# A change to a kernel

A Trainium2 kernel in raw Bass. Each change is traced through the code before it is run; then its result is given, and at the end why.

## The inputs

From the reference program:

~~~python
kernel_name = 'mk_conv_preact_d2_conv_nchw256_r4_98800e'
~~~

The reference program's inputs, by name, type and shape:

~~~text
x: float32 [16, 64, 56, 56]
L0_conv_bn_gamma: float32 [64]
L0_conv_bn_beta: float32 [64]
L0_conv_bn_mean: float32 [64]
L0_conv_bn_var: float32 [64]
L0_conv_qk_w: float32 [128, 64]
L0_conv_v_w: float32 [64, 64]
L1_conv_w_out: float32 [64, 64]
L1_conv_b_out: float32 [64]
~~~

## The kernel

This version passes the check below. Parts that the changes do not touch are left out, as marked.

~~~python
from contextlib import ExitStack
import concourse.bass as bass
from concourse import mybir
F32 = mybir.dt.float32
ALU = mybir.AluOpType
ACT = mybir.ActivationFunctionType
AX_X = mybir.AxisListType.X
P = 128
B, C, H, W = 16, 64, 56, 56
HW = H * W
BP = B // 2
BANK = 512
WS = 7
NI = H // WS
S = WS * WS
SP = 64
ELT = 4 * S
UT = 2 * ELT
HEADS_R = 8
UNITS = BP * NI
VW = 48
# ... lines 22 to 27 stand in the diff
GR = H // RG
HR = GR + 2 * R
WP = W + 2 * R
HALO = HR * WP
RAW = HR * W
PIX = GR * W
LH = 8
HD = C // LH
NK = KS * KS
CH = HD // 2
TILE = CH * (GR + R) * (W + R)
HALF_PLANE = [(0, 0), (0, 1), (0, 2)] + [(dy, dx) for dy in (1, 2) for dx in range(-2, 3)]
# ... lines 40 to 46 left out
def segments(rows, cols):
    if rows * cols <= BANK:
# ... lines 49 to 64 left out
def tile_columns(task):
    if task[0] == "s":
        _, rows, _, cols = region(*HALF_PLANE[task[1]])
        return CH * rows * cols
    return CH * PIX
def span(eng, columns, instructions=1):
    return columns * RATES[eng][0] + instructions * RATES[eng][1]
MODEL = []
def plan(scores, values, soft_first=SOFT_STEPS, soft_last=0, norm_first=False, group=GROUP):
# ... lines 74 to 115 left out
    def vector_step(time, wait):
        if norms and (norms[0][0] <= time + 300 or wait):
            ready, step = norms.pop(0)
# ... lines 119 to 190 left out
    return sum(1 for w, _ in steps if w == who)
# ... lines 192 to 202 left out
def tiles_before(j, who):
    return before(j, lambda steps: count(steps, who))
# ... lines 205 to 210 left out
def build(nc, x, bn_gamma, bn_beta, bn_mean, bn_var, qk_w, v_w, w_out, b_out, out):
    x1_flat = nc.dram_tensor("x1_dram", (1, 2 * C * BP * HW + 2 * R * W), F32).ap()
    x1_dram = x1_flat[0:1, R * W:R * W + 2 * C * BP * HW].rearrange("o (p bp n) -> p (o bp) n", p=2 * C, bp=BP)
    attn_dram = nc.dram_tensor("attn_dram", (2, C, BP, RG, PIX), F32).ap()
    x_rows = x.rearrange("(bp b2) c h w -> (b2 c) bp (h w)", b2=2)
    out_rows = out.rearrange("(bp b2) c h w -> (b2 c) bp (h w)", b2=2)
    attn_rows = attn_dram.rearrange("b2 c bp rg n -> (b2 c) bp (rg n)")
    with ExitStack() as ctx:
        def sem(name):
            return ctx.enter_context(nc.semaphore(name))
        consts = ctx.enter_context(nc.sbuf_tensor("consts", [P, 2400], F32))
        arena = ctx.enter_context(nc.sbuf_tensor("arena", [P, 50400], F32))
        PS = ctx.enter_context(nc.psum_tensor("PS", [P, 8, BANK], F32))
        used = [0, 0]
# ... lines 225 to 228 left out
        def room(n):
            used[1] += n
            assert used[1] <= 50400, used[1]
            return arena[:, used[1] - n:used[1]]
        ident = const(P)
        pair_mean = const(P)
        head_mask = const(HEADS_R)
        w_nat = [const(P) for _ in range(4)]
        w_T_all = const(4 * P)
        w_T = [w_T_all[:, n * P:(n + 1) * P] for n in range(4)]
        wqk_T, wv_T, wout_T = w_T[0:2], w_T[2], w_T[3]
        par = const(5)
        bn_inv, bn_off = const(1), const(1)
        chunk_stats = const(UNITS * 6)
        mean_var = const(BP * 2).rearrange("p (b s) -> p b s", s=2)
        g_mean, g_dev, g_std = const(BP), const(BP), const(BP)
        g_pair = const(2 * BP)
        g_rstd, g_bias = g_pair[:, 0:BP], g_pair[:, BP:2 * BP]
# ... lines 247 to 249 left out
        pair_T = const(P)
        row_par = const(2 * C)
        no_rows = const(R * W)
        t_scale, t_bias, t_tmp = const(BP), const(BP), const(BP)
        xs = room(BP * HW).rearrange("p (b n) -> p b n", b=BP)
        tok = [room(UT) for _ in range(2)]
        qk_sb = [[room(UT + SP) for _ in range(2)] for _ in range(2)]
        v_ch = [room(2 * 4 * SP).rearrange("p (e r s) -> p e r s", e=2, r=4) for _ in range(2)]
        k_bd = [room(2 * HEADS_R * S).rearrange("p (r h s) -> p r h s", r=2, h=HEADS_R) for _ in range(4)]
        v_bd = [[room(16 * VW).rearrange("p (g n) -> p g n", n=VW) for _ in range(2)] for _ in range(2)]
        probs = [room(HEADS_R * SP).rearrange("p (h s) -> p h s", s=SP) for _ in range(4)]
        row_max = [room(HEADS_R) for _ in range(2)]
        probs_T = [room(4 * P).rearrange("p (j n) -> p j n", j=4) for _ in range(2)]
        rden = [room(HEADS_R) for _ in range(2)]
        o_tok = [room(2 * 2 * 2 * C).rearrange("p (e u b c) -> p e u b c", b=2, e=2, u=2) for _ in range(2)]
        res = [room(UT) for _ in range(2)]
        window_end = used[1]
# ... lines 267 to 274 stand in the diff
        smax = room(PIX)
        lsum = room(PIX)
# ... lines 277 to 285 stand in the diff
        masks_ready = sem("masks_ready")
        bufs_zeroed = sem("bufs_zeroed")
        w_transposed = sem("w_transposed")
        wT_ready = sem("wT_ready")
        st = sem("st")
        gn_in = sem("gn_in")
        gn_out = sem("gn_out")
        sq_in = sem("sq_in")
        sq_out = sem("sq_out")
        affine_ready = sem("affine_ready")
# ... lines 296 to 299 left out
        vtr_done = sem("vtr_done")
        vbd_ready = sem("vbd_ready")
# ... lines 302 to 311 left out
        x1_stats = sem("x1_stats")
        res_ready = sem("res_ready")
        added = sem("added")
        pair_ready = sem("pair_ready")
# ... lines 316 to 324 left out
        dprod = sem("dprod")
        dprod_used = sem("dprod_used")
        pprod = sem("pprod")
# ... lines 328 to 330 left out
        lmax_done = sem("lmax_done")
        lsub_done = sem("lsub_done")
        lexp_done = sem("lexp_done")
        lden_done = sem("lden_done")
# ... lines 335 to 344 stand in the diff
            first = arena[:, off:off + 1] if isinstance(u, int) else arena[:, bass.ds(off, 1)]
            return bass.AP(first.tensor, first.offset, [list(first.ap[0]), [1, NI], [NI * W, WS], [NI, WS]])
        def of_pair(t, u):
            return t[:, u // NI:u // NI + 1] if isinstance(u, int) else t[:, bass.ds(u // NI, 1)]
        def residue(buf, e, r):
            return buf[:, e * ELT + r:e * ELT + r + 4 * (SP - 1) + 1:4]
        def units(eng, unit, peel=1):
            for u in range(peel):
                unit(u, u % 2, u == 0, False)
            with eng.Fori(0, (UNITS - 1 - peel) // 2) as i:
                unit(peel + 2 * i, peel % 2, False, False)
                unit(peel + 1 + 2 * i, 1 - peel % 2, False, False)
            for u in range(peel + (UNITS - 1 - peel) // 2 * 2, UNITS):
                unit(u, u % 2, False, u == UNITS - 1)
        def heads(eng, iteration, looped=LH - 4):
# ... lines 360 to 364 left out
            for j in range(2 + looped, LH):
                iteration(j, j % 2, True, True, FULL if j + 1 < LH else LAST)
            iteration(LH, 0, False, True, ONLY_V)
        def multiply(eng, task, jp, buf):
            if task[0] == "s":
                _, t, a, _ = task
                dy, dx = HALF_PLANE[t]
                r0, rows, c0, cols = region(dy, dx)
                X = xh[jp][:, a * CH:(a + 1) * CH]
                tile = buf[:, 0:CH * rows * cols].rearrange("p (c h w) -> p c h w", c=CH, h=rows)
                return [(tile, X[:, :, r0:r0 + rows, c0:c0 + cols],
                         X[:, :, r0 + dy:r0 + dy + rows, c0 + dx:c0 + dx + cols])]
            _, half, ks = task
            X = xh[1 - jp][:, half * CH:(half + 1) * CH]
            ops = []
            for m, k in enumerate(ks):
                dst = dve_extra[m % 2] if m else buf[:, 0:CH * PIX]
                dy, dx = ALL_SHIFTS[k]
                weight = sc[1 - jp][:, k, :].rearrange("p (h w) -> p h w", w=W)
                ops.append((dst.rearrange("p (c h w) -> p c h w", c=CH, h=GR),
                            X[:, :, R + dy:R + dy + GR, R + dx:R + dx + W],
                            weight.unsqueeze(1).to_broadcast([P, CH, GR, W])))
# ... lines 387 to 389 left out
        def await_sums(eng, j, steps, match):
            last = last_tile(steps, match, ("dve", "pool"))
            who = steps[last][0]
            eng.wait_ge(dprod_used if who == "dve" else pprod_used,
                        tiles_before(j, who) + count(steps[:last + 1], who))
        def await_products(eng, j, steps, half):
            for who, made in (("dve", dprod), ("pool", pprod)):
                last = last_tile(steps, lambda t: t[:2] == ("v", half), (who,))
                eng.wait_ge(made, tiles_before(j, who) + count(steps[:last + 1], who))
        def await_operands(eng, j, task, seen):
            if task[0] == "s" and task[2] not in seen:
                seen.add(task[2])
                eng.wait_ge(xh_ready, 2 * j + task[2] + 1)
            if task[0] == "v" and "v" not in seen:
                seen.add("v")
# ... lines 405 to 412 stand in the diff
                sp.dma_start(w_nat[b2][:, rows], qk_w).then_inc(par_loaded, 16)
                sp.dma_start(w_nat[2][rows, rows], v_w).then_inc(par_loaded, 16)
# ... lines 415 to 420 stand in the diff
            for bp in range(BP):
                sp.wait_ge(added, NI * (bp + 1))
                sp.dma_start(x1_dram[:, bp, :], xs[:, bp, :]).then_inc(x1_stored, 16)
            sp.wait_ge(x1_stored, 16 * BP)
            sp.wait_ge(edges_stored, 32)
            def load_half(j, a):
                for b2 in range(2):
                    off = b2 * C * BP * HW + (j * HD + a * CH) * BP * HW
                    at = x1_flat[0:1, off:off + 1] if isinstance(j, int) else x1_flat[0:1, bass.ds(off, 1)]
                    src = bass.AP(at.tensor, at.offset, [[PIX, C], [BP * HW, CH], [1, RAW]])
                    sp.dma_start(raw[a][b2 * C:(b2 + 1) * C], src).then_inc(raw_loaded[a], 16)
            def store_half(j, a):
                for b2 in range(2):
                    c0 = j * HD + a * CH
                    dst = attn_dram[b2, c0:c0 + CH] if isinstance(j, int) else attn_dram[b2, bass.ds(c0, CH)]
                    sp.dma_start(dst.rearrange("c bp rg n -> (bp rg) c n"),
                                 o_loc[b2 * C:(b2 + 1) * C]).then_inc(o_stored, 16)
            for j in range(2):
                for a in range(2):
# ... lines 440 to 446 stand in the diff
                        store_half(j - 1, a)
                    if not isinstance(j, int) or j + 2 < LH:
                        sp.wait_ge(xh_ready, 2 * (j + 1) + a + 1)
# ... lines 450 to 467 stand in the diff
                i = nc.gpsimd.memset(w, 0.0)
            i.then_inc(w_zeroed, 1)
            nc.gpsimd.memset(ident, 0.0)
            nc.gpsimd.memset(pair_mean, 0.5)
# ... lines 472 to 476 left out
            nc.gpsimd.affine_select(out=ident, in_=ident, compare_op=ALU.not_equal, fill=1.0, base=0,
                                    pattern=[[-1, P]], channel_multiplier=1)
            groups = pair_mean.rearrange("p (j k) -> p j k", k=2)
            nc.gpsimd.affine_select(out=groups, in_=groups, compare_op=ALU.is_ge, fill=0.0, base=0,
                                    pattern=[[-2, C], [0, 2]], channel_multiplier=1)
            for n in range(2):
                nc.gpsimd.affine_select(out=row_sel[:, n * C:(n + 1) * C], in_=row_sel[:, n * C:(n + 1) * C],
                                        compare_op=ALU.is_ge, fill=0.0, base=RG * BP * n, pattern=[[1, C]],
# ... lines 485 to 492 left out
            for n in range(2):
                nc.gpsimd.affine_select(out=row_sel[:, n * C:(n + 1) * C], in_=row_sel[:, n * C:(n + 1) * C],
                                        compare_op=ALU.is_ge, fill=0.0, base=RG - 1 - RG * BP * n, pattern=[[-1, C]],
                                        channel_multiplier=RG)
            nc.gpsimd.affine_select(out=groups, in_=groups, compare_op=ALU.is_ge, fill=0.0, base=1,
# ... lines 498 to 501 left out
            for u in range(2):
# ... lines 503 to 505 left out
                nc.gpsimd.memset(v_ch[u], 0.0)
# ... lines 507 to 510 left out
            for u in range(2):
                for e in range(2):
                    nc.gpsimd.memset(v_bd[u][e][0:SP, :, 32:33], 1.0)
                    i = nc.gpsimd.memset(v_bd[u][e][SP:P, :, 33:34], 1.0)
            i.then_inc(bufs_zeroed, 1)
            def expand_keys(k, up):
                b2, e = k // 2, k % 2
                for r in range(2):
                    keys = residue(qk_sb[up][b2], e, 2 + r)[:, 0:S]
                    i = nc.gpsimd.tensor_tensor(k_bd[k][:, r], keys.unsqueeze(1).to_broadcast([P, HEADS_R, S]),
                                                head_mask.unsqueeze(2).to_broadcast([P, HEADS_R, S]), ALU.mult)
                i.then_inc(kbd_ready, 1)
            def add_residual(u, up):
                pool.wait_ge(res_ready, 2 * u + 2)
                v = unit_pixels(u)
                nc.gpsimd.tensor_tensor(v, v, res[up].rearrange("p (i a c) -> p i a c", i=NI, a=WS),
                                        ALU.add).then_inc(added, 1)
            def unit(u, up, first, last):
                for k in range(4):
# ... lines 530 to 533 left out
                    expand_keys(k, up)
                    if k == 1 and not (isinstance(u, int) and u < 2):
                        add_residual(u - 2, up)
            units(pool, unit, peel=2)
            add_residual(UNITS - 2, 0)
            add_residual(UNITS - 1, 1)
            pool.wait_ge(x1_stored, 16 * BP)
            for q in xh:
                nc.gpsimd.memset(q[:, :, :, 0:R], 0.0)
                i = nc.gpsimd.memset(q[:, :, :, R + W:WP], 0.0)
            i.then_inc(pads_zeroed, 1)
            pool.wait_ge(pads_zeroed, 1)
            def iteration(j, jp, do_s, do_v, steps):
                n, done = 0, tiles_before(j, "pool")
                seen = set()
                for who, task in steps:
# ... lines 550 to 552 left out
                    if not (isinstance(j, int) and j == 0 and n < SLOTS['pool']):
                        pool.wait_ge(pprod_used, done + n + 1 - SLOTS['pool'])
                    (o, a, b), = multiply(pool, task, jp, pool_ring[slot(jp, j, n, "pool")])
                    nc.gpsimd.tensor_tensor(o, a, b, ALU.mult).then_inc(pprod, 1)
                    n += 1
            heads(pool, iteration)
        @block.scalar
# ... lines 560 to 567 stand in the diff
                nc.scalar.activation(tok[up].rearrange("p (i a c) -> p i a c", i=NI, a=WS), unit_pixels(u),
                                     ACT.Identity, bias=of_pair(t_bias, u), scale=of_pair(t_scale, u)
                                     ).then_inc(tok_ready, 1)
            def copy_qk(u, up, b2):
                act.wait_ge(proj_done, 3 * u + b2 + 1)
                nc.scalar.activation(qk_sb[up][b2][:, 0:UT], PS[:, 0, 0:UT], ACT.Copy).then_inc(proj_copied, 1)
            def copy_v(u, up):
                act.wait_ge(proj_done, 3 * u + 3)
# ... lines 576 to 583 stand in the diff
                i.then_inc(vbd_ready, 1)
            def exponentials(n, k):
                act.wait_ge(sub_done, n + 1)
                nc.scalar.activation(probs[k][:, :, 0:S], probs[k][:, :, 0:S], ACT.Exp,
                                     scale=ATT_SCALE).then_inc(exp_done, 1)
            def copy_transposed(n, k, ready=True):
                act.wait_ge(pt_done, n + 1)
                if not (isinstance(n, int) and n < 2):
                    act.wait_ge(pv_done, n - 1)
                nc.scalar.activation(probs_T[k % 2].rearrange("p j n -> p (j n)"), PS[:, 4 + k % 2, :],
# ... lines 594 to 597 left out
            copy_v(0, 0)
            def unit(u, up, first, last):
                for k in range(4):
                    n = 4 * u + k
# ... lines 602 to 609 stand in the diff
                        elif k < 3:
# ... lines 611 to 620 stand in the diff
                    row_par[:, bass.ds(n * C + c, 1)]
            def normalise_half(j, jp, a):
                act.wait_ge(raw_loaded[a], 32 * (j + 1))
                for c in range(CH):
                    chan = j * HD + a * CH + c
                    i = nc.scalar.activation(xh[jp][:, a * CH + c, :, R:R + W],
# ... lines 627 to 630 left out
                for n, h in enumerate((0, R + GR)):
                    rows = xh[jp][:, a * CH:(a + 1) * CH, h:h + R, R:R + W]
                    i = nc.scalar.activation(rows, rows, ACT.Copy, scale=edge[:, n:n + 1])
                i.then_inc(xh_ready, 1)
            def copy_scores(j, jp, t, steps):
                await_sums(act, j, steps, lambda task: task[:2] == ("s", t))
                dy, dx = HALF_PLANE[t]
                r0, rows, c0, cols = region(dy, dx)
                segs = segments(rows, cols)
                for sy, sx, py, px in {(dy, dx, 0, 0), (-dy, -dx, -dy, -dx)}:
                    top, left = R + py - r0, R + px - c0
                    dst = sc[jp][:, slot_of(sy, sx), :].rearrange("p (h w) -> p h w", w=W)
                    for s, (a, b) in enumerate(segs):
# ... lines 644 to 646 left out
                        src = PS[:, 2 * (t % 2) + s, 0:(b - a) * cols].rearrange("p (h w) -> p h w", w=cols)
# ... lines 648 to 650 left out
            def iteration(j, jp, do_s, do_v, steps):
                if not do_s:
                    return
                if isinstance(j, int) and j == 0:
# ... lines 655 to 657 left out
                else:
                    act.wait_ge(dprod, tiles_before(j, "dve"))
                    act.wait_ge(pprod, tiles_before(j, "pool"))
                for kind, task in steps:
                    if kind == "copy":
                        copy_scores(j, jp, task, steps)
                    elif kind == "exp":
                        offset, m = task
                        act.wait_ge(lsub_done, SUB_PARTS * (j - offset) + m + 1)
                        v = sc[(jp + offset) % 2][:, m * KS:(m + 1) * KS, :].rearrange("p k n -> p (k n)")
                        nc.scalar.activation(v, v, ACT.Exp).then_inc(lexp_done, 1)
                    elif kind == "pixels" and not (isinstance(j, int) and j + 1 >= LH):
# ... lines 670 to 672 left out
        @block.vector
        def _(dve):
            steps = [0]
            def step(i):
# ... lines 677 to 698 stand in the diff
            dve.wait_ge(w_transposed, 1)
            nc.vector.tensor_copy(w_T_all, PS[:, 1, :]).then_inc(wT_ready, 1)
            dve.wait_ge(sq_out, 1)
            step(nc.vector.reciprocal(bn_off, bn_inv))
# ... lines 703 to 719 stand in the diff
                dve.wait_ge(s_done, n + 1)
                nc.vector.tensor_reduce(row_max[k % 2], bank, AX_X, ALU.max).then_inc(max_done, 1)
                dve.wait_ge(max_done, n + 1)
                if not (isinstance(n, int) and n < 4):
                    dve.wait_ge(pt_done, n - 3)
                nc.vector.tensor_tensor(probs[k][:, :, 0:S], bank,
                                        row_max[k % 2].unsqueeze(2).to_broadcast([P, HEADS_R, S]),
                                        ALU.subtract).then_inc(sub_done, 1)
            def normalise(n, k, up):
                b2, e = k // 2, k % 2
                rd = rden[k % 2].rearrange("p (j q) -> p j q", q=2)
                o = PS[:, 6, 0:8 * VW].rearrange("p (j r n) -> p j r n", j=4, r=2)
                dve.wait_ge(pv_done, n + 1)
                nc.vector.reciprocal(rd, o[:, :, 0, 32:34]).then_inc(rden_done, 1)
                dve.wait_ge(rden_done, n + 1)
                for r in range(2):
                    rows = slice(r * SP, (r + 1) * SP)
                    dst = o_tok[up][rows, e, :, b2, :].rearrange("p q (j d) -> p j q d", j=4)
                    i = nc.vector.tensor_tensor(dst, o[rows, :, r, 0:32].rearrange("p j (q d) -> p j q d", q=2),
                                                rd[rows].unsqueeze(3).to_broadcast([SP, 4, 2, 16]), ALU.mult)
                i.then_inc(norm_done, 1)
            def order_tokens(u, up):
                dve.wait_ge(ot_done, u + 1)
                if not (isinstance(u, int) and u < 2):
                    dve.wait_ge(added, u - 1)
                for e in range(2):
                    src = PS[:, 7, e * 2 * P:(e + 1) * 2 * P].rearrange("p (h r s) -> p h r s", h=2, r=2)[:, :, :, 0:S]
                    dst = res[up][:, e * ELT:(e + 1) * ELT].rearrange("p (s r h) -> p h r s", r=2, h=2)
                    nc.vector.tensor_copy(dst, src).then_inc(res_ready, 1)
            def unit(u, up, first, last):
                for k in range(4):
                    n = 4 * u + k
                    subtract_max(n, k)
                    if not (first and k < 2):
                        normalise(n - 2, (k - 2) % 4, up if k >= 2 else 1 - up)
                    if k == 3 and not first:
# ... lines 756 to 765 stand in the diff
            for u in range(UNITS - 3, UNITS):
# ... lines 767 to 773 stand in the diff
            nc.vector.tensor_copy(row_par, PS[:, 2, 0:2 * C]).then_inc(row_par_ready, 1)
            dve.wait_ge(pads_zeroed, 1)
            def norm_half(j, jp, a):
                if not (isinstance(j, int) and j == 0 and a == 0):
                    dve.wait_ge(o_stored, 64 * j + 32 * a)
                nc.vector.tensor_tensor(o_loc, PS[:, 4:8, 0:PIX],
                                        lden[jp].unsqueeze(1).to_broadcast([P, CH, PIX]),
                                        ALU.mult).then_inc(out_norm, 1)
            def softmax_step(j, jp, m):
                w = PIX // MAX_PARTS
                if m < MAX_PARTS:
                    if m == 0:
                        dve.wait_ge(sc_copied, S_TILES * (j + 1))
                    nc.vector.tensor_reduce(smax[:, m * w:(m + 1) * w],
                                            sc[jp][:, :, m * w:(m + 1) * w].rearrange("p k n -> p n k"),
# ... lines 789 to 791 left out
                if m < SUB_PARTS:
                    if m == 0:
                        dve.wait_ge(lmax_done, MAX_PARTS * (j + 1))
                    v = sc[jp][:, m * KS:(m + 1) * KS, :]
                    nc.vector.tensor_tensor(v, v, smax.unsqueeze(1).to_broadcast([P, KS, PIX]),
                                            ALU.subtract).then_inc(lsub_done, 1)
                    return
                m -= SUB_PARTS
                if m < MAX_PARTS:
                    if m == 0:
                        dve.wait_ge(lexp_done, SUB_PARTS * (j + 1))
                    nc.vector.tensor_reduce(lsum[:, m * w:(m + 1) * w],
                                            sc[jp][:, :, m * w:(m + 1) * w].rearrange("p k n -> p n k"),
                                            AX_X, ALU.add).then_inc(lsum_done, 1)
                    return
                dve.wait_ge(lsum_done, MAX_PARTS * (j + 1))
                nc.vector.reciprocal(lden[jp], lsum).then_inc(lden_done, 1)
            def iteration(j, jp, do_s, do_v, steps):
# ... lines 810 to 812 left out
                for who, task in steps:
                    if who == "norm":
# ... lines 815 to 818 left out
                        else:
                            dve.wait_ge(dprod_used, tiles_before(j, "dve"))
                            dve.wait_ge(pprod_used, tiles_before(j, "pool"))
# ... lines 822 to 832 left out
                    if task[0] == "s":
                        _, rows, _, cols = region(*HALF_PLANE[task[1]])
                        w = CH // 2 * rows * cols
                        nc.vector.tensor_tensor(*ops[0], ALU.mult).then_inc(dlink, 1)
                        linked += 1
                        dve.wait_ge(dlink, linked)
                        nc.vector.tensor_tensor(buf[:, 0:w], buf[:, 0:w], buf[:, w:2 * w], ALU.add).then_inc(dprod, 1)
                    elif len(ops) == 1:
                        nc.vector.tensor_tensor(*ops[0], ALU.mult).then_inc(dprod, 1)
                    else:
                        total = buf[:, 0:CH * PIX]
                        nc.vector.tensor_tensor(*ops[0], ALU.mult).then_inc(dlink, 1)
                        dve.wait_ge(dprod, done + n)
                        nc.vector.tensor_tensor(*ops[1], ALU.mult).then_inc(dlink, 1)
                        linked += 2
                        summed = linked
                        for m in range(1, len(ops)):
                            if m + 1 < len(ops):
                                if m > 1:
                                    dve.wait_ge(dlink, summed)
                                nc.vector.tensor_tensor(*ops[m + 1], ALU.mult).then_inc(dlink, 1)
                                linked += 1
                            dve.wait_ge(dlink, summed)
                            i = nc.vector.tensor_tensor(total, total, dve_extra[m % 2], ALU.add)
                            if m + 1 < len(ops):
                                i.then_inc(dlink, 1)
                                linked += 1
                                summed = linked
                            else:
                                i.then_inc(dprod, 1)
# ... lines 863 to 878 stand in the diff
            pe.wait_ge(par_loaded, 16 * 16)
# ... lines 880 to 891 stand in the diff
                if not (isinstance(u, int) and u == 0 and b2 == 0):
                    pe.wait_ge(proj_copied, 3 * u + b2)
                nc.tensor.matmul(PS[:, 0, 0:UT], wqk_T[b2], tok[up], start=True, stop=True).then_inc(proj_done, 1)
# ... lines 895 to 907 stand in the diff
                pe.wait_ge(kbd_ready, n + 1)
                if not (isinstance(n, int) and n < 2):
                    pe.wait_ge(sub_done, n - 1)
                for r in range(2):
                    dst = PS[r * SP:(r + 1) * SP, 2 + k % 2, :].rearrange("p (h s) -> p h s", s=SP)[:, :, 0:S]
                    i = nc.tensor.matmul(dst, residue(qk_sb[up][b2], e, r), k_bd[k][:, r], start=True, stop=True)
                i.then_inc(s_done, 1)
            def transpose_probs(n, k):
                pe.wait_ge(exp_done, n + 1)
                if not (isinstance(n, int) and n < 2):
                    pe.wait_ge(pt_copied, n - 1)
                for j in range(4):
                    i = nc.tensor.transpose(PS[:, 4 + k % 2, j * P:(j + 1) * P],
                                            probs[k][:, 2 * j:2 * j + 2, :].rearrange("p h s -> p (h s)"), ident)
                i.then_inc(pt_done, 1)
            def weigh_values(n, k, up, vbd):
                b2, e = k // 2, k % 2
                pe.wait_ge(pt_copied, n + 1)
                pe.wait_ge(vbd_ready, vbd)
                if not (isinstance(n, int) and n == 0):
                    pe.wait_ge(norm_done, n)
                for j in range(4):
                    g = b2 * 4 + j
                    i = nc.tensor.matmul(PS[:, 6, 2 * VW * j:2 * VW * (j + 1)], probs_T[k % 2][:, j, :],
                                         v_bd[up][e][:, g:g + 9:8, :], start=True, stop=True)
                i.then_inc(pv_done, 1)
            def transpose_output(u, up):
                pe.wait_ge(norm_done, 4 * u + 4)
                if not (isinstance(u, int) and u == 0):
                    pe.wait_ge(res_ready, 2 * u)
                for e in range(2):
                    for h in range(2):
                        q = 2 * e + h
                        i = nc.tensor.transpose(PS[:, 7, q * P:(q + 1) * P], o_tok[up][:, e, h].rearrange("p b c -> p (b c)"), ident)
                i.then_inc(ot_done, 1)
            for b2 in range(2):
                project_qk(0, 0, b2)
            project_v(0, 0)
            def unit(u, up, first, last):
# ... lines 947 to 954 stand in the diff
                        m = (k - 2) % 4
                        weigh_values(n - 2, m, up if k >= 2 else 1 - up,
                                     2 * u + m % 2 + 1 - (0 if k >= 2 else 2))
                    if not last:
                        if k in (1, 2):
                            project_qk(u + 1, 1 - up, k - 1)
                        elif k == 3:
# ... lines 962 to 973 stand in the diff
            for n in range(2):
                for b2 in range(2):
                    i = nc.tensor.matmul(PS[b2 * C:(b2 + 1) * C, 2, n * C:(n + 1) * C], row_sel[0:2 * BP, n * C:(n + 1) * C],
                                         pair_T[0:2 * BP, b2 * C:(b2 + 1) * C], start=True, stop=True)
            i.then_inc(sel_done, 1)
            def iteration(j, jp, do_s, do_v, steps):
                made = {"dve": tiles_before(j, "dve"), "pool": tiles_before(j, "pool")}
                n = {"dve": 0, "pool": 0}
                tiles = [step for step in steps if step[0] in ("dve", "pool")]
                sums = {}
                for _, task in tiles:
                    sums.setdefault(task[:2], []).append(task)
                for who, task in tiles:
                    first, last = task == sums[task[:2]][0], task == sums[task[:2]][-1]
                    ring, ready, used_up = (dve_ring, dprod, dprod_used) if who == "dve" else \
                        (pool_ring, pprod, pprod_used)
# ... lines 990 to 992 left out
                    if task[0] == "s":
                        _, t, a, folded = task
                        chans = CH // 2 if folded else CH
                        _, rows, _, cols = region(*HALF_PLANE[t])
                        if first and not (isinstance(j, int) and j == 0 and t < 2):
                            pe.wait_ge(sc_copied, S_TILES * j + copies_until(steps, t - 2))
                        for c in range(chans):
                            for s, (lo, hi) in enumerate(segments(rows, cols)):
                                i = nc.tensor.matmul(
                                    PS[:, 2 * (t % 2) + s, 0:(hi - lo) * cols], ident,
                                    buf[:, (c * rows + lo) * cols:(c * rows + hi) * cols],
                                    start=(first and c == 0), stop=(last and c == chans - 1))
                        i.then_inc(used_up, 1)
                    else:
                        _, half, ks = task
                        if first and not (isinstance(j, int) and j == 1 and half == 0):
                            pe.wait_ge(out_norm, 2 * (j - 1) + half)
                        for c in range(CH):
                            i = nc.tensor.matmul(PS[:, 4 + c, 0:PIX], ident, buf[:, c * PIX:(c + 1) * PIX],
                                                 start=first, stop=last)
# ... lines 1013 to 1024 stand in the diff
        "L0_conv_v_w", "L1_conv_w_out", "L1_conv_b_out"]
def kernel(**inputs):
    import numpy as _np
# ... lines 1028 to 1032 left out
    for name in _INS:
        a = _np.ascontiguousarray(inputs[name])
        arrays[f"in_{name}_dram"] = a
        args.append(nc.dram_tensor(f"in_{name}_dram", a.shape, _mybir.dt.from_np(a.dtype), kind="ExternalInput").ap())
    args.append(nc.dram_tensor("out_dram", (B, C, H, W), _mybir.dt.float32, kind="ExternalOutput").ap())
# ... lines 1038 to 1040 left out
~~~

## The check

Each version is built for the chip and then run in the instruction-level simulator with its race detector on. The run must end, and the outputs must be finite and agree with the reference within bounds. A version can fail by a data race, a semaphore race, a deadlock, NaN or inf, wrong values, a read of memory that it has not written, or a refusal by the build. The simulator fills memory that was never written with NaN and refuses most reads of bytes that still belong to an earlier tile.

## Change 1, to the kernel above

~~~diff
--- before.py
+++ after.py
@@ -22,6 +22,14 @@
 ATT_SCALE = 16 ** -0.5
 BN_EPS = 1e-6
 GN_EPS = 1e-5
+CHUNKS = 7
+STATS_UNIT = 6
+STATS_OF = [range(CHUNKS + (BP - 1) * CHUNKS * q // (4 * STATS_UNIT), CHUNKS + (BP - 1) * CHUNKS * (q + 1) // (4 * STATS_UNIT))
+            for q in range(4 * STATS_UNIT)]
+TV = 1
+PV = 1
+PEEL = STATS_UNIT + 1
+PAIRS_OF_TURN = [slice(0, 1), slice(1, BP), slice(0, BP)]
 KS = 5
 R = 2
 RG = 8
@@ -267,8 +275,11 @@
         assert used[1] <= 50400
         used[1] = 0
         raw = [room(CH * RAW).rearrange("p (c n) -> p c n", c=CH) for _ in range(2)]
-        xh = [room(HD * HALO).rearrange("p (c h w) -> p c h w", c=HD, h=HR) for _ in range(2)]
-        sc = [room(NK * PIX).rearrange("p (k n) -> p k n", k=NK) for _ in range(2)]
+        xh, sc = [], []
+        for _ in range(2):
+            xh.append(room(HD * HALO).rearrange("p (c h w) -> p c h w", c=HD, h=HR))
+            sc.append(room(NK * PIX).rearrange("p (k n) -> p k n", k=NK))
+        early_pairs = (used[1] - HD * HALO - NK * PIX) // HW
         dve_ring = [room(TILE) for _ in range(SLOTS['dve'])]
         dve_extra = [room(CH * PIX) for _ in range(2)]
         pool_ring = [room(TILE) for _ in range(SLOTS['pool'])]
@@ -277,9 +288,8 @@
         lden = [room(PIX) for _ in range(2)]
         o_loc = room(CH * PIX).rearrange("p (c n) -> p c n", c=CH)
         used[1] = 0
-        x1_in = [room(HW) for _ in range(3)]
-        at_in = [room(HW) for _ in range(3)]
-        fin = [room(HW) for _ in range(2)]
+        x1_in = [room(HW) for _ in range(BP)]
+        at_in = [room(HW) for _ in range(BP)]
         x_loaded = [sem(f"x_loaded{i}") for i in range(BP)]
         par_loaded = sem("par_loaded")
         w_zeroed = sem("w_zeroed")
@@ -335,10 +345,11 @@
         lsum_done = sem("lsum_done")
         out_norm = sem("out_norm")
         o_stored = sem("o_stored")
-        fin_loaded = [sem(f"fin_loaded{i}") for i in range(3)]
+        x1_reloaded = [sem(f"x1_reloaded{i}") for i in range(BP)]
+        attn_loaded = [sem(f"attn_loaded{i}") for i in range(BP)]
         fproj = sem("fproj")
         fin_ready = sem("fin_ready")
-        out_stored = [sem("out_stored0"), sem("out_stored1")]
+        out_stored = sem("out_stored")
         block = ctx.enter_context(nc.Block())
         def unit_pixels(u):
             off = (u // NI) * HW + (u % NI) * W
@@ -405,8 +416,7 @@
                 eng.wait_ge(lexp_done, SUB_PARTS * j)
         @block.sync
         def _(sp):
-            for bp in range(BP):
-                sp.dma_start(xs[:, bp, :], x_rows[:, bp, :]).then_inc(x_loaded[bp], 16)
+            sp.dma_start(xs[:, 0, :], x_rows[:, 0, :]).then_inc(x_loaded[0], 16)
             sp.wait_ge(w_zeroed, 1)
             for b2 in range(2):
                 rows = slice(b2 * C, (b2 + 1) * C)
@@ -415,6 +425,8 @@
                 sp.dma_start(w_nat[3][rows, rows], w_out).then_inc(par_loaded, 16)
                 for n, v in enumerate((bn_gamma, bn_beta, bn_mean, bn_var, b_out)):
                     sp.dma_start(par[rows, n:n + 1], v.rearrange("(c o) -> c o", o=1)).then_inc(par_loaded, 16)
+            for bp in range(1, BP):
+                sp.dma_start(xs[:, bp, :], x_rows[:, bp, :]).then_inc(x_loaded[bp], 16)
             sp.wait_ge(no_rows_ready, 1)
             sp.dma_start(x1_flat[0:1, 0:R * W], no_rows[0:1, :]).then_inc(edges_stored, 16)
             sp.dma_start(x1_flat[0:1, R * W + 2 * C * BP * HW:], no_rows[0:1, :]).then_inc(edges_stored, 16)
@@ -440,7 +452,14 @@
                     if j:
                         sp.wait_ge(xh_ready, a + 1)
                     load_half(j, a)
+            def reload_x1(bp):
+                sp.dma_start(x1_in[bp], x1_dram[:, bp, :]).then_inc(x1_reloaded[bp], 16)
             def iteration(j, jp, do_s, do_v, steps):
+                if isinstance(j, int) and j == LH:
+                    sp.wait_ge(dprod, tiles_before(LH, "dve"))
+                    sp.wait_ge(pprod, tiles_before(LH, "pool"))
+                    for bp in range(early_pairs):
+                        reload_x1(bp)
                 for a in range(2):
                     if do_v:
                         sp.wait_ge(out_norm, 2 * (j - 1) + a + 1)
@@ -450,18 +469,14 @@
                         load_half(j + 2, a)
             heads(sp, iteration)
             sp.wait_ge(o_stored, 16 * 4 * LH)
-            def load_pair(bp):
-                sp.dma_start(at_in[bp % 3], attn_rows[:, bp, :]).then_inc(fin_loaded[bp % 3], 16)
-                sp.dma_start(x1_in[bp % 3], x1_dram[:, bp, :]).then_inc(fin_loaded[bp % 3], 16)
-            for bp in range(3):
-                load_pair(bp)
+            for bp in range(BP):
+                if bp >= early_pairs:
+                    reload_x1(bp)
+                sp.dma_start(at_in[bp], attn_rows[:, bp, :]).then_inc(attn_loaded[bp], 16)
             for bp in range(BP):
                 sp.wait_ge(fin_ready, 2 * bp + 2)
-                sp.dma_start(out_rows[:, bp, :], fin[bp % 2]).then_inc(out_stored[bp % 2], 16)
-                if bp + 3 < BP:
-                    load_pair(bp + 3)
-            for q in out_stored:
-                sp.wait_ge(q, 16 * BP // 2)
+                sp.dma_start(out_rows[:, bp, :], x1_in[bp]).then_inc(out_stored, 16)
+            sp.wait_ge(out_stored, 16 * BP)
         @block.gpsimd
         def _(pool):
             for w in w_nat:
@@ -560,8 +575,11 @@
         def _(act):
             act.wait_ge(wT_ready, 1)
             nc.scalar.activation(bn_inv, bn_off, ACT.Sqrt).then_inc(sq_out, 1)
-            act.wait_ge(sq_in, 1)
-            nc.scalar.activation(g_dev, g_std, ACT.Sqrt).then_inc(sq_out, 1)
+            def group_roots(turn):
+                pairs = PAIRS_OF_TURN[turn]
+                act.wait_ge(sq_in, turn + 1)
+                nc.scalar.activation(g_dev[:, pairs], g_std[:, pairs], ACT.Sqrt).then_inc(sq_out, 1)
+            group_roots(0)
             act.wait_ge(affine_ready, 1)
             act.wait_ge(bufs_zeroed, 2)
             def gather(u, up):
@@ -576,8 +594,8 @@
                 nc.scalar.activation(v_ch[up][:, :, :, 0:S], PS[:, 0, 0:UT].rearrange("p (e s r) -> p e r s", e=2, r=4),
                                      ACT.Relu).then_inc(proj_copied, 1)
             def place_values(u, up, e):
-                act.wait_ge(vtr_done, 2 * u + e + 1)
-                groups = PS[:, 1, 0:2 * P].rearrange("p (g n) -> p g n", n=16)
+                act.wait_ge(vtr_done, u + 1)
+                groups = PS[:, 1, e * 2 * P:(e + 1) * 2 * P].rearrange("p (g n) -> p g n", n=16)
                 for h in range(2):
                     rows = slice(h * SP, h * SP + S)
                     i = nc.scalar.activation(v_bd[up][e][rows, :, h * 16:h * 16 + 16], groups[rows], ACT.Copy)
@@ -602,8 +620,8 @@
                     if not (first and k == 0):
                         copy_transposed(n - 1, (k - 1) % 4)
                     exponentials(n, k)
-                    if k < 2:
-                        place_values(u, up, k)
+                    if k - PV in (0, 1):
+                        place_values(u, up, k - PV)
                     if not last:
                         if k == 0:
                             gather(u + 1, 1 - up)
@@ -611,10 +629,12 @@
                             copy_qk(u + 1, 1 - up, k - 1)
                         else:
                             copy_v(u + 1, 1 - up)
-            units(act, unit)
+                if isinstance(u, int) and u == STATS_UNIT:
+                    group_roots(1)
+                    act.wait_ge(affine_ready, 2)
+            units(act, unit, peel=PEEL)
             copy_transposed(4 * UNITS - 1, 3)
-            act.wait_ge(sq_in, 2)
-            nc.scalar.activation(g_dev, g_std, ACT.Sqrt).then_inc(sq_out, 1)
+            group_roots(2)
             act.wait_ge(row_par_ready, 1)
             def param(n, c):
                 return row_par[:, n * C + c:n * C + c + 1] if isinstance(c, int) else \
@@ -677,22 +697,44 @@
                 steps[0] += 1
                 i.then_inc(st, 1)
                 dve.wait_ge(st, steps[0])
-            def group_stats(turn, chunks):
-                for bp in range(BP):
-                    i = nc.vector.bn_aggr(mean_var[:, bp, :], chunk_stats[:, bp * chunks * 6:(bp + 1) * chunks * 6])
+            def group_stats(stage, turn, chunks):
+                b0, b1 = PAIRS_OF_TURN[turn].start, PAIRS_OF_TURN[turn].stop
+                mean, var = mean_var[:, b0:b1, 0], mean_var[:, b0:b1, 1]
+                g_m, g_d, g_s, tmp = (t[:, b0:b1] for t in (g_mean, g_dev, g_std, t_tmp))
+                paired = PS[:, 1, b0:b1]
+                if stage == 0:
+                    for bp in range(b0, b1):
+                        i = nc.vector.bn_aggr(mean_var[:, bp, :], chunk_stats[:, bp * chunks * 6:(bp + 1) * chunks * 6])
+                    step(i)
+                    nc.vector.tensor_copy(tmp, mean).then_inc(gn_in, 1)
+                elif stage == 1:
+                    dve.wait_ge(gn_out, 2 * turn + 1)
+                    step(nc.vector.tensor_copy(g_m, paired))
+                    step(nc.vector.tensor_tensor(g_d, mean, g_m, ALU.subtract))
+                    step(nc.vector.tensor_tensor(g_s, g_d, g_d, ALU.mult))
+                    nc.vector.tensor_tensor(tmp, g_s, var, ALU.add).then_inc(gn_in, 1)
+                elif stage == 2:
+                    dve.wait_ge(gn_out, 2 * turn + 2)
+                    nc.vector.tensor_scalar(g_s, paired, GN_EPS, None, ALU.add).then_inc(sq_in, 1)
+                else:
+                    dve.wait_ge(sq_out, turn + 2)
+                    step(nc.vector.reciprocal(g_rstd[:, b0:b1], g_d))
+                    return nc.vector.scalar_tensor_tensor(out=g_bias[:, b0:b1], in0=g_m, scalar=-1.0,
+                                                          in1=g_rstd[:, b0:b1], op0=ALU.mult, op1=ALU.mult)
+            def stats(chunks):
+                for n in chunks:
+                    if n % CHUNKS == 0:
+                        dve.wait_ge(x_loaded[n // CHUNKS], 16)
+                    w = HW // CHUNKS
+                    i = nc.vector.bn_stats(chunk_stats[:, 6 * n:6 * n + 6],
+                                           xs[:, n // CHUNKS, n % CHUNKS * w:(n % CHUNKS + 1) * w])
+                return i
+            def affine(i, pairs):
                 step(i)
-                nc.vector.tensor_copy(t_tmp, mean_var[:, :, 0]).then_inc(gn_in, 1)
-                dve.wait_ge(gn_out, 2 * turn + 1)
-                step(nc.vector.tensor_copy(g_mean, PS[:, 0, 0:BP]))
-                step(nc.vector.tensor_tensor(g_dev, mean_var[:, :, 0], g_mean, ALU.subtract))
-                step(nc.vector.tensor_tensor(g_std, g_dev, g_dev, ALU.mult))
-                nc.vector.tensor_tensor(t_tmp, g_std, mean_var[:, :, 1], ALU.add).then_inc(gn_in, 1)
-                dve.wait_ge(gn_out, 2 * turn + 2)
-                nc.vector.tensor_scalar(g_std, PS[:, 0, 0:BP], GN_EPS, None, ALU.add).then_inc(sq_in, 1)
-                dve.wait_ge(sq_out, turn + 2)
-                step(nc.vector.reciprocal(g_rstd, g_dev))
-                return nc.vector.scalar_tensor_tensor(out=g_bias, in0=g_mean, scalar=-1.0, in1=g_rstd,
-                                                      op0=ALU.mult, op1=ALU.mult)
+                nc.vector.tensor_scalar(t_scale[:, pairs], g_rstd[:, pairs], bn_inv, None, ALU.mult)
+                nc.vector.tensor_scalar(t_bias[:, pairs], g_bias[:, pairs], bn_inv, bn_off, ALU.mult,
+                                        ALU.add).then_inc(affine_ready, 1)
+            step(stats(range(CHUNKS)))
             dve.wait_ge(par_loaded, 16 * 16)
             dve.wait_ge(masks_ready, 3)
             nc.vector.tensor_scalar(bn_off, par[:, 3:4], BN_EPS, None, ALU.add).then_inc(wT_ready, 1)
@@ -703,17 +745,12 @@
             step(nc.vector.tensor_tensor(bn_inv, bn_off, par[:, 0:1], ALU.mult))
             step(nc.vector.tensor_tensor(t_tmp[:, 0:1], par[:, 2:3], bn_inv, ALU.mult))
             step(nc.vector.tensor_tensor(bn_off, par[:, 1:2], t_tmp[:, 0:1], ALU.subtract))
-            for bp in range(BP):
-                dve.wait_ge(x_loaded[bp], 16)
-                for k in range(7):
-                    n = 7 * bp + k
-                    i = nc.vector.bn_stats(chunk_stats[:, 6 * n:6 * n + 6], xs[:, bp, k * 448:(k + 1) * 448])
-            step(i)
-            step(group_stats(0, 7))
             for n in range(2):
                 nc.vector.tensor_reduce(edge[:, n:n + 1], edge_ones[:, n * 16:(n + 1) * 16], AX_X, ALU.min)
-            nc.vector.tensor_scalar(t_scale, g_rstd, bn_inv, None, ALU.mult)
-            nc.vector.tensor_scalar(t_bias, g_bias, bn_inv, bn_off, ALU.mult, ALU.add).then_inc(affine_ready, 1)
+            step(nc.vector.memset(t_tmp, 0.0))
+            for stage in range(4):
+                i = group_stats(stage, 0, CHUNKS)
+            affine(i, PAIRS_OF_TURN[0])
             dve.wait_ge(bufs_zeroed, 2)
             def subtract_max(n, k):
                 bank = PS[:, 2 + k % 2, :].rearrange("p (h s) -> p h s", s=SP)[:, :, 0:S]
@@ -756,10 +793,16 @@
                         order_tokens(u - 1, 1 - up)
                     if k == 3 and not (isinstance(u, int) and u < 3):
                         unit_stats(u - 3)
+                    if isinstance(u, int) and u < STATS_UNIT:
+                        step(stats(STATS_OF[n]))
+                    if isinstance(u, int) and u == STATS_UNIT and k >= 1:
+                        i = group_stats(k - 1, 1, CHUNKS)
+                        if k == 3:
+                            affine(group_stats(3, 1, CHUNKS), PAIRS_OF_TURN[1])
             def unit_stats(u):
                 s = chunk_stats[:, 6 * u:6 * u + 6] if isinstance(u, int) else chunk_stats[:, bass.ds(6 * u, 6)]
                 nc.vector.bn_stats(s, unit_pixels(u)).then_inc(x1_stats, 1)
-            units(dve, unit, peel=3)
+            units(dve, unit, peel=PEEL)
             normalise(4 * UNITS - 2, 2, 1)
             normalise(4 * UNITS - 1, 3, 1)
             order_tokens(UNITS - 1, 1)
@@ -767,7 +810,9 @@
                 dve.wait_ge(added, u + 1)
                 unit_stats(u)
             dve.wait_ge(x1_stats, UNITS)
-            group_stats(1, NI).then_inc(pair_ready, 1)
+            for stage in range(4):
+                i = group_stats(stage, 2, NI)
+            i.then_inc(pair_ready, 1)
             dve.wait_ge(sel_done, 1)
             nc.vector.tensor_copy(pair_T[0:2 * BP], PS[0:2 * BP, 1, 0:P]).then_inc(pair_ready, 1)
             dve.wait_ge(sel_done, 2)
@@ -863,16 +908,13 @@
                     n += 1
             heads(dve, iteration)
             for bp in range(BP):
-                dve.wait_ge(fin_loaded[bp % 3], 32 * (bp // 3 + 1))
-                if bp >= 2:
-                    dve.wait_ge(out_stored[bp % 2], 16 * (bp // 2))
+                dve.wait_ge(x1_reloaded[bp], 16)
                 for g in range(2):
                     dve.wait_ge(fproj, 2 * bp + g + 1)
-                    cols = slice(g * 4 * PIX, (g + 1) * 4 * PIX)
-                    nc.vector.scalar_tensor_tensor(
-                        out=fin[bp % 2][:, cols].rearrange("p (k n) -> p k n", k=4), in0=PS[:, 4 * g:4 * g + 4, 0:PIX],
-                        scalar=par[:, 4:5], in1=x1_in[bp % 3][:, cols].rearrange("p (k n) -> p k n", k=4),
-                        op0=ALU.add, op1=ALU.add).then_inc(fin_ready, 1)
+                    x1_part = x1_in[bp][:, g * 4 * PIX:(g + 1) * 4 * PIX].rearrange("p (k n) -> p k n", k=4)
+                    nc.vector.scalar_tensor_tensor(out=x1_part, in0=PS[:, 4 * g:4 * g + 4, 0:PIX],
+                                                   scalar=par[:, 4:5], in1=x1_part,
+                                                   op0=ALU.add, op1=ALU.add).then_inc(fin_ready, 1)
         @block.tensor
         def _(pe):
             pe.wait_ge(masks_ready, 3)
@@ -880,12 +922,12 @@
             for n, w in enumerate(w_nat):
                 i = nc.tensor.transpose(PS[:, 1, n * P:(n + 1) * P], w, ident)
             i.then_inc(w_transposed, 1)
-            def pair_means(turn):
-                for k in range(2):
-                    pe.wait_ge(gn_in, 2 * turn + k + 1)
-                    nc.tensor.matmul(PS[:, 0, 0:BP], pair_mean, t_tmp, start=True, stop=True).then_inc(gn_out, 1)
-            pair_means(0)
+            def pair_means(turn, k):
+                pe.wait_ge(gn_in, 2 * turn + k + 1)
+                nc.tensor.matmul(PS[:, 1, 0:BP], pair_mean, t_tmp, start=True, stop=True).then_inc(gn_out, 1)
             pe.wait_ge(wT_ready, 2)
+            for k in range(2):
+                pair_means(0, k)
             def project_qk(u, up, b2):
                 if b2 == 0:
                     pe.wait_ge(tok_ready, u + 1)
@@ -895,13 +937,14 @@
             def project_v(u, up):
                 pe.wait_ge(proj_copied, 3 * u + 2)
                 nc.tensor.matmul(PS[:, 0, 0:UT], wv_T, tok[up], start=True, stop=True).then_inc(proj_done, 1)
-            def transpose_v(u, up, e):
+            def transpose_v(u, up):
                 pe.wait_ge(proj_copied, 3 * u + 3)
-                if not (isinstance(u, int) and u == 0 and e == 0):
-                    pe.wait_ge(vbd_ready, 2 * u + e)
-                for r in range(2):
-                    i = nc.tensor.transpose(PS[:, 1, r * P:(r + 1) * P],
-                                            v_ch[up][:, e, 2 * r:2 * r + 2, :].rearrange("p r s -> p (r s)"), ident)
+                if not (isinstance(u, int) and u == 0):
+                    pe.wait_ge(vbd_ready, 2 * u)
+                for e in range(2):
+                    for r in range(2):
+                        i = nc.tensor.transpose(PS[:, 1, (2 * e + r) * P:(2 * e + r + 1) * P],
+                                                v_ch[up][:, e, 2 * r:2 * r + 2, :].rearrange("p r s -> p (r s)"), ident)
                 i.then_inc(vtr_done, 1)
             def scores(n, k, up):
                 b2, e = k // 2, k % 2
@@ -947,8 +990,8 @@
                 for k in range(4):
                     n = 4 * u + k
                     scores(n, k, up)
-                    if k < 2:
-                        transpose_v(u, up, k)
+                    if k == TV:
+                        transpose_v(u, up)
                     if not (first and k == 0):
                         transpose_probs(n - 1, (k - 1) % 4)
                     if not (first and k < 2):
@@ -962,12 +1005,18 @@
                             project_v(u + 1, 1 - up)
                     if k == 3 and not first:
                         transpose_output(u - 1, 1 - up)
-            units(pe, unit)
+                    if isinstance(u, int) and u == STATS_UNIT and k >= 2:
+                        pe.wait_ge(vbd_ready, 2 * u + 2)
+                        pair_means(1, k - 2)
+                if isinstance(u, int) and u == STATS_UNIT:
+                    pe.wait_ge(sq_in, 2)
+            units(pe, unit, peel=PEEL)
             transpose_probs(4 * UNITS - 1, 3)
             for k in (2, 3):
                 weigh_values(4 * UNITS - 4 + k, k, 1, 2 * UNITS)
             transpose_output(UNITS - 1, 1)
-            pair_means(1)
+            for k in range(2):
+                pair_means(2, k)
             pe.wait_ge(pair_ready, 1)
             nc.tensor.transpose(PS[0:2 * BP, 1, 0:P], g_pair, ident).then_inc(sel_done, 1)
             pe.wait_ge(pair_ready, 2)
@@ -1013,12 +1062,12 @@
                         i.then_inc(used_up, 1)
             heads(pe, iteration)
             for bp in range(BP):
-                pe.wait_ge(fin_loaded[bp % 3], 32 * (bp // 3 + 1))
+                pe.wait_ge(attn_loaded[bp], 16)
                 for g in range(2):
                     if bp:
                         pe.wait_ge(fin_ready, 2 * bp + g - 1)
                     for k in range(4 * g, 4 * g + 4):
-                        i = nc.tensor.matmul(PS[:, k, 0:PIX], wout_T, at_in[bp % 3][:, k * PIX:(k + 1) * PIX],
+                        i = nc.tensor.matmul(PS[:, k, 0:PIX], wout_T, at_in[bp][:, k * PIX:(k + 1) * PIX],
                                              start=True, stop=True)
                     i.then_inc(fproj, 1)
 _INS = ["x", "L0_conv_bn_gamma", "L0_conv_bn_beta", "L0_conv_bn_mean", "L0_conv_bn_var", "L0_conv_qk_w",
~~~

### Trace

1. Hunks in order.
 - Constants: CHUNKS, STATS_UNIT, STATS_OF, TV, PV, PEEL=7, PAIRS_OF_TURN.
 - Arena layout: xh and sc become interleaved (xh0, sc0, xh1, sc1). early_pairs is new, x1_in and at_in have 8 buffers each, and fin is gone.
 - Semaphores: x1_reloaded[8], attn_loaded[8], a single out_stored.
 - SP: x pair 0 first, pairs 1..7 after the weights; early reload of x1; new final loads and stores.
 - ACT: group_roots(turn), place_values on the two halves of bank 1, peel 7.
 - DVE: staged group_stats, stats, affine, stats spread over units 0..5, in-place final add.
 - PE: pair_means in bank 1, one transpose_v per unit at k==1, turns 0, 1 and 2.

2. STATS_OF and peel. UNITS = 64. STATS_OF[q] runs from 7+49q//24 to 7+49(q+1)//24. q=0 gives 7..8, and q=23 ends at 55. No range is empty, so `step(stats(...))` always has an instruction. The peeled units are 0..6. Fori runs (64-1-7)//2 = 28 trips over 7..62, and unit 63 is last. Parities are 1 then 0 in the loop and 1 for unit 63, which is consistent.

3. chunk_stats aliasing. The chunks of pairs 1..7 sit in columns 42..335. unit_stats(0..2), in units 3..5, write columns 0..17. Turn 1 aggregates at unit 6, k=1. Column 42 is first rewritten by unit_stats(7) in unit 10. Disjoint.

4. Could in-place residuals spoil the late stats of x? Pair 1 pixels are first changed by add_residual(8), which waits for `res_ready` 18. DVE produces that after unit 5. Ordered.

5. Turn 0. `step(nc.vector.memset(t_tmp, 0.0))` fills the seven columns that the matmul reads but turn 0 does not write. gn_in goes 1, 2 and gn_out 1, 2. sq_in is 1, and sq_out is 2, matching `turn + 2`. Bank 1 still holds the transposed weights until `pe.wait_ge(wT_ready, 2)`, whose second increment is on the copy out of bank 1.

6. Turn 1, unit 6.
 - DVE k=1 raises gn_in to 3.
 - PE k=2 waits for vbd_ready 14. ACT reaches that at k=2 through place_values(6, e=1), which needs sub_done 27, given before DVE's stage 1.
 - gn_out is then 3 and DVE stage 1 makes gn_in 4. PE k=3 makes gn_out 4, stage 2 makes sq_in 2, and ACT's group_roots(1) after its unit 6 makes sq_out 3.
 - ACT's k=3 work needs PE project_v(7), issued before pair_means(1,1).
 No cycle exists. transpose_v(7) rewrites bank 1 after `pe.wait_ge(sq_in, 2)`, so DVE's read is over.

7. Does gather(8) see its scale? It is issued in unit 7, after `act.wait_ge(affine_ready, 2)`. Gathers up to 7 read column 0 only, and turn 1 writes columns 1..7.

8. Values path. transpose_v fills columns 0..511 of bank 1 once per unit, vtr_done = u+1, and place_values waits for exactly that. The next transpose waits for vbd_ready 2u. weigh_values at k=2 needs 2u+1 (ACT k=1) and at k=3 needs 2u+2 (ACT k=2). These close.

9. Turn 2. gn_in is 5, 6; gn_out 5, 6; sq_in 3; sq_out 4. Bank 1 is free, since weigh_values waited for vbd_ready 128.

10. New arena addresses, in fp32 columns.
 - CH=4, HD=8, RAW=11*56=616, HALO=11*60=660, PIX=392, NK=25.
 - raw: 0..4927. xh0: 4928..10207. sc0: 10208..20007. xh1: 20008..25287. sc1: 25288..35087.
 - Before, xh1 stood at 10208..15487.
 - The first phase has xs at 0..25087, with pair 7 at 21952..25087, and tok[0] from 25088.
 So xh1 now lies over xs pairs 6 and 7 and the start of tok[0].

11. Who writes xh1 first? Pool: after `add_residual(UNITS - 1, 1)` it runs `pool.wait_ge(x1_stored, 16 * BP)` and then `nc.gpsimd.memset(q[:, :, :, 0:R], 0.0)` for both xh. Is tok[0] finished? x1_stored needs added 64, which needs res_ready from order_tokens(63). That needs PE's transpose_output(63), issued after every projection. Closed for tok.

12. Is DVE finished with xs pair 7? After order_tokens(63), DVE runs `for u in range(UNITS - 3, UNITS)`, with `dve.wait_ge(added, u + 1)` and unit_stats(u), whose `nc.vector.bn_stats(s, unit_pixels(u))` reads xs. These are units 61, 62 and 63, all in pair 7. Their completion is counted in x1_stats. Neither Pool nor SP waits for x1_stats, pair_ready or anything later from DVE on this path. SP waits for `added`, stores, and x1_stored rises. The store orders the DMA's own read, not DVE's. The last DVE event before Pool's memset is res_ready of unit 63, which precedes all three bn_stats.

13. Do the bytes meet? Unit 62 reads rows 6, 14, ... of pair 7; row 6 is columns 21952+336 = 22288..22343. The pad of xh1 at channel 3, row 5 starts at 20008+3*660+5*60 = 22288. The memset zeroes 22288 and 22289 on all partitions, exactly inside unit 62's read. In the earlier layout xh ended at 15487, in pair 4 (units 32..39), whose stats DVE issued long before res_ready of unit 63. The overlap is therefore new and unordered. On an unlucky schedule the group statistics would also read zeros.

14. Other writers of the area: ACT's normalise_half follows row_par_ready, which DVE gives after the stats. raw lies over pairs 0 and 1, whose stats are old. Only Pool's pads are exposed.

15. Early reload. early_pairs = 20008//3136 = 6, so x1_in[0..5] ends at 18815, inside raw, xh0 and sc0. Iteration 8 uses xh1 and sc1, and SP waits for all products of earlier iterations. The other loads follow o_stored. x1_in ends at 25088 and at_in at 50176, under 50400.

16. Final part. fproj and fin_ready alternate as before; x1_reloaded and attn_loaded each carry one DMA. The in-place output is stored after fin_ready 2bp+2. No fault here.

17. Weighing: the staged statistics, the bank 1 handshakes and the final loads hold. The moved xh1 places Pool's pad memsets over xs pixels that DVE's last three bn_stats read, with no wait joining them. The store takes time, so values may well come out right, but the access pair is unordered on every schedule. The forecast is a data race in SBUF.

Verdict before the run: it fails with a data race (chance of passing: 5 in 100).

### Result

The version failed with a data race.

~~~text
RaceCondition: Single-core race (core 0)
WRITE(arena) without proper synchronization with prior op READ(arena) which is DVE instruction #1563, but this WRITE is only synchronized with DVE instructions through #1562.
Prior Instruction I-3147 : DVE BNStats wait:S[added]>=62 out=[dt.float32@consts_set+1661:[[2400, 128], [1, 6]]] in=[dt.float32@arena_set+22232:[[50400, 128], [1, 8], [448, 7], [8, 7]]]  update:S[x1_stats]++1
Current Instruction I-560 :  PL Memset out=[dt.float32@arena_set+20008:[[50400, 128], [60, 88], [1, 2]]] mode=Const constant=0 
~~~

## Trying a fix

Steps 12 and 13 found this: the unordered read is DVE's BNStats for unit 61 (`added`>=62, start 22232 in pair 7), the write Pool's pad Memset from 20008. Pool must wait until `x1_stats` reaches `UNITS`, which also covers units 62, 63 and the right-hand pads.

~~~diff
--- before.py
+++ after.py
@@ -554,4 +554,5 @@
             add_residual(UNITS - 1, 1)
             pool.wait_ge(x1_stored, 16 * BP)
+            pool.wait_ge(x1_stats, UNITS)
             for q in xh:
                 nc.gpsimd.memset(q[:, :, :, 0:R], 0.0)
~~~

Each `unit_stats` adds one to `x1_stats`, so 64 is reached only after the last read of `xs`, and all pad memsets follow it. The final reads need only `added`, which Pool has already raised through both `add_residual` calls, so no cycle arises. No buffer or count changes. The remaining risk is a second fault hidden behind this one, in the early reload over `xh` and `sc` or in the larger `at_in` area; the printed waits appear to cover both. Chance of passing: 88 in 100.

The patched version passed the check.

The pass confirms that waiting for `x1_stats` to reach `UNITS` cures the race, and that no second fault lay behind it in the simulator; the patched version was not run on a chip. The count of 64 in `x1_stats` covers only DVE's reads of `xs`: the store of the last pair also reads `xs` and may end later, and the kept `pool.wait_ge(x1_stored, 16 * BP)` covers that read. The wait gives up only the overlap of the pad memsets with DVE's last statistics. Making SP wait for `x1_stats` before the last pair's store would also order them, but would hold back the store as well.

## Why change 1 failed

Where two engines access the same bytes and at least one of them writes, the later access needs a semaphore path from the earlier one. The checker enforces this, and the Trainium skill's architecture overview calls unsynced concurrent access a real hazard.

On a chip nothing guarantees the order, and an early memset would put zeros into the statistics. The last pair's 1.6 MB store probably outlasts the short reads, so actual damage is uncertain (not run).

The trace in hindsight. The forecast was right, and steps 12 and 13 decided it. The checker named unit 61, an earlier read of the same set than the unit 62 of step 13; the argument of step 12 covers all three. Recounted, 20008, 22288, 15487 and `early_pairs` = 6 stand. The patched version keeps the staged statistics, the bank 1 handshakes, the early reload and the in-place final add, and it passed with them.

To carry over. When buffers of a later phase are moved in a shared arena, recompute which earlier buffer lies under each, and for each new writer check that its waits cover every engine's and DMA's last access there; a finished DMA store of those bytes does not by itself cover another engine's reads.
